# A change to a kernel

A Trainium2 kernel in raw Bass. Each change is traced through the code before it is run; then its result is given, and at the end why.

## The inputs

From the reference program:

~~~python
kernel_name = 'mk_xattn_ffn_d4_seqx_r4_0bbb23'
~~~

The reference program's inputs, by name, type and shape:

~~~text
x: float32 [4, 512, 256]
ctx_768: float32 [4, 64, 192]
L0_xattn_w_q: float32 [256, 1024]
L0_xattn_w_k: float32 [192, 1024]
L0_xattn_w_v: float32 [192, 1024]
L0_xattn_w_out: float32 [1024, 256]
L0_xattn_b_out: float32 [256]
L0_ffn_W1: float32 [256, 1024]
L0_ffn_b1: float32 [1024]
L0_ffn_A1: float32 [3, 256, 8]
L0_ffn_B1: float32 [3, 8, 1024]
L0_ffn_R1: float32 [256, 3]
L0_ffn_W2: float32 [1024, 256]
L0_ffn_b2: float32 [256]
L0_ffn_A2: float32 [3, 1024, 8]
L0_ffn_B2: float32 [3, 8, 256]
L0_ffn_R2: float32 [1024, 3]
L1_xattn_Wq: float32 [256, 256]
L1_xattn_bq: float32 [256]
L1_xattn_Wk: float32 [256, 192]
L1_xattn_bk: float32 [256]
L1_xattn_Wv: float32 [256, 192]
L1_xattn_bv: float32 [256]
L1_xattn_Wo: float32 [256, 256]
L1_xattn_bo: float32 [256]
L1_ffn_w1: float32 [1024, 256]
L1_ffn_conv_w: float32 [1024, 1, 3]
L1_ffn_conv_b: float32 [1024]
L1_ffn_w2: float32 [256, 1024]
L2_xattn_Wq: float32 [256, 256]
L2_xattn_bq: float32 [256]
L2_xattn_Wk: float32 [192, 256]
L2_xattn_bk: float32 [256]
L2_xattn_Wv: float32 [192, 256]
L2_xattn_bv: float32 [256]
L2_xattn_W1: float32 [256, 512]
L2_xattn_b1: float32 [512]
L2_xattn_W2: float32 [512, 256]
L2_xattn_b2: float32 [256]
L2_ffn_Wqkv: float32 [6, 256, 3072]
L2_ffn_q_scale: float32 [6, 64]
L2_ffn_k_scale: float32 [6, 64]
L2_ffn_Wo: float32 [6, 1024, 256]
L2_ffn_ln_g: float32 [6, 256]
L2_ffn_ln_b: float32 [6, 256]
L2_ffn_W1: float32 [6, 256, 1364]
L2_ffn_b1: float32 [6, 1364]
L2_ffn_W2: float32 [6, 682, 256]
L2_ffn_b2: float32 [6, 256]
L3_xattn_Wq: float32 [256, 256]
L3_xattn_bq: float32 [256]
L3_xattn_Wk: float32 [192, 256]
L3_xattn_bk: float32 [256]
L3_xattn_Wv: float32 [192, 256]
L3_xattn_bv: float32 [256]
L3_xattn_Wo: float32 [256, 256]
L3_xattn_bo: float32 [256]
L3_xattn_scale: float32 [1]
L3_ffn_routing_W: float32 [8, 256]
L3_ffn_expert_bias: float32 [8]
L3_ffn_sW1: float32 [256, 128]
L3_ffn_sb1: float32 [128]
L3_ffn_sW2: float32 [128, 256]
L3_ffn_sb2: float32 [256]
L3_ffn_rW1: float32 [8, 256, 128]
L3_ffn_rb1: float32 [8, 128]
L3_ffn_rW2: float32 [8, 128, 256]
L3_ffn_rb2: float32 [8, 256]
~~~

## The kernel

This version passes the check below. Parts that the changes do not touch are left out, as marked.

~~~python
from contextlib import ExitStack
import concourse.bass as bass
from concourse import mybir
F32 = mybir.dt.float32
BF16 = mybir.dt.bfloat16
F32R = mybir.dt.float32r
ALU = mybir.AluOpType
ACT = mybir.ActivationFunctionType
AX = mybir.AxisListType
P = 128
B = 4
T = 512
# ... lines 13 to 15 left out
KEYS = 64
# ... lines 17 to 20 left out
def upper(x):
    names = "abcd"[:len(x.shape) - 2]
    last = " ".join(names)
    return x.bitcast(BF16).rearrange(f"p {last} (n half) -> p {last} n half", half=2)[(slice(None),) * (len(x.shape)) + (1,)]
# ... lines 25 to 29 left out
    def __init__(self, sem, per, ahead=0):
        self.sem, self.per, self.ahead = sem, per, ahead
    def at(self, it, k=0):
        return it * self.per + k + self.ahead
# ... lines 34 to 45 left out
class Section:
# ... lines 47 to 49 left out
    def sb(self, name, shape, dt=F32):
        return self.ctx.enter_context(self.nc.sbuf_tensor(f"{self.name}_{name}", shape, dt))
    def sig(self, name, per=1, ahead=0):
        sem = self.ctx.enter_context(self.nc.semaphore(f"{self.name}_{name}"))
        self.numbers.append(sem.num)
# ... lines 55 to 61 left out
class LayerNorm:
    def __init__(self, s, K, ps, squares=None, banks=(0, 1)):
        self.K, self.ps = K, ps
# ... lines 65 to 69 left out
        self.mean_ready = s.sig("mean_ready")
        self.centered_ready = s.sig("centered_ready")
        self.squares_ready = s.sig("squares_ready")
        self.var_ready = s.sig("var_ready")
        self.log_ready = s.sig("log_ready")
        self.rstd_ready = s.sig("rstd_ready")
        self.xn_ready = s.sig("xn_ready")
    def pe_mean(self, pe, x_of):
        for k in range(KD):
            ins = pe.matmul(self.ps[:, self.mean_bank, :], self.K.mean[:, :], x_of(k), start=k == 0, stop=k == KD - 1)
        ins.then_inc(self.mean_ready.sem, 1)
    def pe_var(self, pe, it):
        pe.wait_ge(self.squares_ready.sem, self.squares_ready.at(it, 1))
        for k in range(KD):
            ins = pe.matmul(self.ps[:, self.var_bank, :], self.K.mean[:, :], self.sq[:, k, :], start=k == 0, stop=k == KD - 1)
        ins.then_inc(self.var_ready.sem, 1)
    def dve_center(self, dve, it, x_all_of):
        dve.wait_ge(self.mean_ready.sem, self.mean_ready.at(it, 1))
        mean = self.ps[:, self.mean_bank:self.mean_bank + 1, :].broadcast_to([P, KD, T])
        dve.tensor_tensor(self.xc[:, :, :], x_all_of, mean, ALU.subtract).then_inc(self.centered_ready.sem, 1)
    def dve_scale(self, dve, it):
        dve.wait_ge(self.rstd_ready.sem, self.rstd_ready.at(it, 1))
        rstd = self.rstd[:, :].rearrange("p (a t) -> p a t", a=1).broadcast_to([P, KD, T])
        dve.tensor_tensor(self.xn[:, :, :], self.xc[:, :, :], rstd, ALU.mult).then_inc(self.xn_ready.sem, 1)
    def act_squares(self, act, it):
        act.wait_ge(self.centered_ready.sem, self.centered_ready.at(it, 1))
        act.activation(self.sq[:, :, :], self.xc[:, :, :], ACT.Square).then_inc(self.squares_ready.sem, 1)
    def act_rstd(self, act, it):
        act.wait_ge(self.var_ready.sem, self.var_ready.at(it, 1))
        act.activation(self.rstd[:, :], self.ps[:, self.var_bank, :], ACT.Ln, bias=self.K.eps[:, :]).then_inc(self.log_ready.sem, 1)
        act.wait_ge(self.log_ready.sem, self.log_ready.at(it, 1))
        act.activation(self.rstd[:, :], self.rstd[:, :], ACT.Exp, scale=-0.5).then_inc(self.rstd_ready.sem, 1)
def cross_attention(nc, K, name, H, hd, w, scale=1.0, scale_in=None, ffn=None):
    A = H * hd
    NC = A // P
    nh = P // hd
    NP = H // 2
    CB = nh * KEYS
    CH = H * KEYS // BANK
    VB = -(-A // BANK)
    VW = min(BANK, A)
    OW = 2 * (hd + 1)
    WIDE = NT * OW > BANK
# ... lines 113 to 119 stand in the diff
        ps = ctx.enter_context(nc.psum_tensor(f"{name}_ps", [P, 8, BANK], F32))
        ln = LayerNorm(s, K, ps, banks=(7, 7))
        wq = s.sb("wq", [P, KD, A])
        wk = s.sb("wk", [P, 2, A])
        wv = s.sb("wv", [P, 2, A])
        wo = s.sb("wo", [P, NC, D]) if not ffn else None
        w1 = s.sb("w1", [P, NC, 2 * D]) if ffn else None
        w2 = s.sb("w2", [P, HF, D]) if ffn else None
        b1 = s.sb("b1", [P, HF]) if ffn else None
        biased = w["bq"] is not None
        bq = s.sb("bq", [P, NC]) if biased else None
        bk = s.sb("bk", [P, NC]) if biased else None
        bv = s.sb("bv", [P, NC]) if biased else None
        bo = s.sb("bo", [P, KD])
        qscale = s.sb("qscale", [P, 1]) if scale_in is not None else None
# ... lines 135 to 145 stand in the diff
        hid = s.sb("hid", [P, HF, T]) if ffn else None
        qTu = qT[:, :, :, :].bitcast(BF16).rearrange("p u c (t half) -> p u c t half", half=2)[:, :, :, :, 1]
        kblku = kblk[:, :, :, :, :].bitcast(BF16).rearrange("p b c j (n half) -> p b c j n half", half=2)[:, :, :, :, :, 1]
        kv_loaded, loaded = s.sig("wk_wv_loaded"), s.sig("weights_loaded")
        ctx_loaded, vclear = s.sig("ctx_loaded"), s.sig("vblk_cleared")
        k_ready, k_taken = s.sig("k_ready", KF), s.sig("kblk_ready", KF)
        v_ready, v_taken = s.sig("v_ready"), s.sig("vblk_ready")
        q_ready, q_taken = s.sig("q_ready", NC), s.sig("q_taken", NC)
        s_ready, s_max = s.sig("scores_ready", NT * CH), s.sig("scores_maxed", NT * CH)
        mt_ready, mt_taken = s.sig("max_turned"), s.sig("max_taken")
        st_ready, p_ready = s.sig("scoresT_ready", NP), s.sig("prob_ready", NP)
        o_ready, rec_ready, o_norm = s.sig("out_ready", NP), s.sig("recip_ready", NP), s.sig("out_normed", NP)
        ot_ready, ot_taken = s.sig("outT_ready", NC), s.sig("outT_taken", NC)
        h_ready, h_taken = s.sig("hid_ready", 4), s.sig("hid_taken", 4)
        y_ready, x_done = s.sig("y_ready"), s.sig("x_done")
        block = s.block()
        n_loads = [0]
        def heads(b):
# ... lines 164 to 176 stand in the diff
            else:
                main = [("turn", b, 0), ("turn", b, 1)]
                for c in range(NC):
                    main.append(("out", b, c))
                    if c + 2 < NC:
                        main.append(("turn", b, c + 2))
            chunks = [("chunk", b + 1, n) for n in range(NT * CH)] if b + 1 < B else []
            norm = [("mean", b + 2), ("var", b + 2), ("scale", b + 2)] if b + 2 < B else []
            order = chunks[:2] + main[:1] + norm[:1]
            chunks, main = chunks[2:], main[1:]
            for i, piece in enumerate(main):
                done, more = len(chunks) * i // len(main), len(chunks) * (i + 1) // len(main)
                order += chunks[done:more]
                if i == len(main) // 2:
                    order += norm[1:2]
                order.append(piece)
            order += norm[2:3]
            if b + 1 < B:
                order += [("exact", b + 1, 0), ("maxturn", b + 1)]
            return order + [("update", b)]
        lead = [("mean", 0)]
        for n in range(KF):
            lead.append(("key", 0, n))
        lead.append(("var", 0))
        for b in range(B):
            lead.append(("val_in", b))
        lead += [("scale", 0)] + [("query", 0, c) for c in range(NC)] + [("mean", 1)]
        lead += [("chunk", 0, n) for n in range(NT * CH)]
        lead += [("var", 1), ("exact", 0, 0), ("maxturn", 0), ("scale", 1)]
        order = lead
        for b in range(B):
            order = order + heads(b) + tail(b)
        @block.sync
        def _(sp):
            def load(dst, src):
                n_loads[0] += 16
                sp.dma_start(dst, src).then_inc(loaded.sem, 16)
            for half in range(2):
                for k, rows in CK:
                    sp.dma_start(ctx2[0:rows, k, :, half, :], w["ctxT"][k * P:k * P + rows, :].rearrange("p (b n) -> p b n", b=B))\
                        .then_inc(ctx_loaded.sem, 16)
            for dst, src in ((wk, w["wk"]), (wv, w["wv"])):
                sp.dma_start(dst[:, 0, :], src[0:P, :]).then_inc(kv_loaded.sem, 16)
# ... lines 220 to 225 left out
            if scale_in is not None:
                load(qscale[:, :], scale_in.rearrange("(a n) -> a n", a=1).broadcast_to([P, 1]))
# ... lines 228 to 237 left out
        def _(pe):
# ... lines 239 to 242 left out
            def key(n):
                if n == 0:
                    pe.wait_ge(ctx_loaded.sem, 64)
                    pe.wait_ge(kv_loaded.sem, 64)
                if n >= 2:
                    pe.wait_ge(k_taken.sem, n - 1)
                for i in range(KC):
                    c = n * KC + i
                    for k, rows in CK:
                        ins = pe.matmul(ps[:, 2 + n % 2, i * B * KEYS:(i + 1) * B * KEYS], wk[0:rows, k, c * P:(c + 1) * P],
                                        ctx2[0:rows, k, :, 0, :], start=k == 0, stop=k == 1)
                ins.then_inc(k_ready.sem, 1)
            def val_in(b):
                if b:
                    pe.wait_ge(v_taken.sem, v_taken.at(b))
                for n in range(VB):
                    for k, rows in CK:
                        ins = pe.matmul(ps[:, 5 + n, 0:VW], ctx2[0:rows, k, b, :, :], wv[0:rows, k, n * VW:(n + 1) * VW],
                                        start=k == 0, stop=k == 1)
                ins.then_inc(v_ready.sem, 1)
            def query(b, c):
                if c == 0:
                    pe.wait_ge(ln.xn_ready.sem, ln.xn_ready.at(b, 1))
                    if b == 0:
                        pe.wait_ge(loaded.sem, n_loads[0])
                        pe.wait_ge(k_taken.sem, KF)
                if c >= 2:
                    pe.wait_ge(q_taken.sem, q_taken.at(b, c - 1))
                for k in range(KD):
                    ins = pe.matmul(ps[:, 2 + c % 2, :], wq[:, k, c * P:(c + 1) * P], ln.xn[:, k, :],
                                    start=k == 0, stop=k == KD - 1)
                ins.then_inc(q_ready.sem, 1)
            def chunk(b, n):
                if n == 0:
                    pe.wait_ge(q_taken.sem, q_taken.at(b, NC))
                    if b:
                        pe.wait_ge(o_norm.sem, o_norm.at(b - 1, NP))
                if n >= 2:
                    pe.wait_ge(s_max.sem, s_max.at(b, n - 1))
                t, at = n // CH, n % CH * BANK // CB
                for i in range(BANK // CB):
                    ins = pe.matmul(ps[:, n % 2, i * CB:(i + 1) * CB], qTu[:, b % 2, at + i, t * P:(t + 1) * P],
                                    kblku[:, b, at + i, :, :], start=True, stop=True)
                ins.then_inc(s_ready.sem, 1)
            def exact(b, j):
# ... lines 288 to 304 stand in the diff
                pe.wait_ge(ln.log_ready.sem, min(B, b + 2))
                for t in range(NT):
                    ins = pe.transpose(ps[0:H, 7, t * P:(t + 1) * P], mtok[:, t, :], K.ident[:, :])
                ins.then_inc(mt_ready.sem, 1)
            def value(b, j):
                pe.wait_ge(p_ready.sem, p_ready.at(b, j + 1))
                behind = 1 if WIDE else 2
                if j >= behind:
# ... lines 313 to 319 stand in the diff
                    pe.wait_ge(o_norm.sem, o_norm.at(b, NP))
                    if b + 1 < B:
                        pe.wait_ge(q_taken.sem, q_taken.at(b + 1, NC))
                if c >= 2:
                    pe.wait_ge(ot_taken.sem, ot_taken.at(b, c - 1))
                for t in range(NT):
                    ins = pe.transpose(ps[:, 2 + c % 2, t * P:(t + 1) * P], otok[:, t, c * P:(c + 1) * P], K.ident[:, :])
                ins.then_inc(ot_ready.sem, 1)
            def out(b, c):
                pe.wait_ge(ot_taken.sem, ot_taken.at(b, c + 1))
                for m in range(KD):
                    ins = pe.matmul(ps[:, Y_BANKS[m], :], wo[:, c, m * P:(m + 1) * P], oT[:, c, :],
                                    start=c == 0, stop=c == NC - 1)
                if c == NC - 1:
                    ins.then_inc(y_ready.sem, 1)
            def up(b, f):
                if f == 0:
                    pe.wait_ge(ot_taken.sem, ot_taken.at(b, NC))
                if f >= 2:
                    pe.wait_ge(h_taken.sem, h_taken.at(b, f - 1))
                for c in range(NC):
                    ins = pe.matmul(ps[:, 2 + f % 2, :], w1[:, c, f * P:(f + 1) * P], oT[:, c, :],
                                    start=c == 0, stop=c == NC - 1)
                ins.then_inc(h_ready.sem, 1)
            def down(b, f):
                pe.wait_ge(h_taken.sem, h_taken.at(b, f + 1))
                for m in range(KD):
                    ins = pe.matmul(ps[:, Y_BANKS[m], :], w2[:, f, m * P:(m + 1) * P], hid[:, f, :],
                                    start=f == 0, stop=f == HF - 1)
                if f == HF - 1:
                    ins.then_inc(y_ready.sem, 1)
            for what, b, *at in order:
                if what == "mean":
                    mean(b)
                elif what == "var":
                    ln.pe_var(pe, b)
                elif what == "key":
                    key(*at)
                elif what == "val_in":
                    val_in(b)
                elif what == "query":
                    query(b, *at)
                elif what == "chunk":
                    chunk(b, *at)
                elif what == "exact":
                    exact(b, *at)
                elif what == "shift":
                    shift(b, *at)
                elif what == "maxturn":
                    maxturn(b)
                elif what == "value":
                    value(b, *at)
                elif what == "turn":
                    turn(b, *at)
                elif what == "out":
                    out(b, *at)
                elif what == "up":
                    up(b, *at)
                elif what == "down":
# ... lines 379 to 387 stand in the diff
                dve.wait_ge(k_ready.sem, n + 1)
                if n == 0:
                    dve.wait_ge(loaded.sem, n_loads[0])
                for i in range(KC):
                    c = n * KC + i
                    keys = ps[:, 2 + n % 2, i * B * KEYS:(i + 1) * B * KEYS].rearrange("p (b n) -> p b n", b=B)
                    for j in range(nh):
                        if biased:
                            ins = dve.tensor_scalar(kblk[:, :, c, j, :], keys, bk[:, c:c + 1], K.rows(hd, j), ALU.add, ALU.mult)
                        else:
                            ins = dve.tensor_scalar(kblk[:, :, c, j, :], keys, K.rows(hd, j), None, ALU.mult)
                ins.then_inc(k_taken.sem, 1)
            def query(b, c):
                dve.wait_ge(q_ready.sem, q_ready.at(b, c + 1))
                if scale_in is not None:
                    dve.tensor_scalar(qT[:, b % 2, c, :], ps[:, 2 + c % 2, :], bq[:, c:c + 1], qscale[:, 0:1],
                                      ALU.add, ALU.mult).then_inc(q_taken.sem, 1)
                else:
                    dve.tensor_scalar(qT[:, b % 2, c, :], ps[:, 2 + c % 2, :], bq[:, c:c + 1], None,
                                      ALU.add).then_inc(q_taken.sem, 1)
            def chunk(b, n):
                dve.wait_ge(s_ready.sem, s_ready.at(b, n + 1))
                at = n % CH * (BANK // KEYS)
                dve.tensor_reduce(mtok[:, n // CH, at:at + BANK // KEYS], ps[:, n % 2, :].rearrange("p (h n) -> p h n", n=KEYS),
                                  AX.X, ALU.max).then_inc(s_max.sem, 1)
            def value(b, j):
                dve.wait_ge(o_ready.sem, o_ready.at(b, j + 1))
                tiles = NT // 2 if WIDE else NT
                parts = [ps[:, a, 0:tiles * OW].rearrange("p (t g e) -> p t g e", t=tiles, g=2)
                         for a in ((0, 1) if WIDE else (j % 2,))]
                for a, part in enumerate(parts):
                    ins = dve.reciprocal(rec[:, j % 2, a * tiles:(a + 1) * tiles, :], part[:, :, :, hd])
                ins.then_inc(rec_ready.sem, 1)
                dve.wait_ge(rec_ready.sem, rec_ready.at(b, j + 1))
                for a, part in enumerate(parts):
                    at = slice(a * tiles, (a + 1) * tiles)
                    r = rec[:, j % 2, at, :].rearrange("p t (g e) -> p t g e", e=1)
                    to = otok[:, at, 2 * j * hd:2 * (j + 1) * hd].rearrange("p t (g e) -> p t g e", g=2)
                    ins = dve.tensor_tensor(to, part[:, :, :, 0:hd], r.broadcast_to([P, tiles, 2, hd]), ALU.mult)
                ins.then_inc(o_norm.sem, 1)
            def update(b):
                dve.wait_ge(y_ready.sem, y_ready.at(b, 1))
                for m in range(KD):
                    xm = K.x[:, m, b, 1:T + 1]
                    ins = dve.scalar_tensor_tensor(out=xm, in0=ps[:, Y_BANKS[m], :], scalar=bo[:, m:m + 1], in1=xm,
                                                   op0=ALU.add, op1=ALU.add)
                ins.then_inc(x_done.sem, 1)
            for what, b, *at in order:
                if what == "mean":
                    ln.dve_center(dve, b, K.x[:, :, b, 1:T + 1])
                elif what == "scale":
                    ln.dve_scale(dve, b)
                elif what == "key":
                    key(*at)
                elif what == "query" and biased:
                    query(b, *at)
                elif what == "chunk":
# ... lines 445 to 451 stand in the diff
                    update(b)
        @block.scalar
        def _(act):
            act.preload_act_table_set("natural_log_exp_and_others")
            act.wait_ge(vclear.sem, 2)
            def val_in(b):
                act.wait_ge(v_ready.sem, v_ready.at(b, 1))
                for g in range(2):
                    half = slice(g * KEYS, (g + 1) * KEYS)
                    src = ps[half, 5:5 + VB, 0:VW].rearrange("p a (j g e) -> p (a j) g e", g=2, e=hd)
                    ins = act.activation(vblk[half, b, :, g * (hd + 1):g * (hd + 1) + hd], src[:, :, g, :], ACT.Copy)
                ins.then_inc(v_taken.sem, 1)
            def turn(b, c):
                act.wait_ge(ot_ready.sem, ot_ready.at(b, c + 1))
                if biased:
                    act.activation(oT[:, c, :], ps[:, 2 + c % 2, :], ACT.Identity, bias=bv[:, c:c + 1]).then_inc(ot_taken.sem, 1)
                else:
# ... lines 469 to 477 stand in the diff
                        act.wait_ge(q_ready.sem, q_ready.at(b - 1, NC))
                    ln.act_squares(act, b)
                elif what == "var":
                    ln.act_rstd(act, b)
                elif what == "val_in":
                    val_in(b)
                elif what == "query" and not biased:
                    c = at[0]
                    act.wait_ge(q_ready.sem, q_ready.at(b, c + 1))
                    act.activation(qT[:, b % 2, c, :], ps[:, 2 + c % 2, :], ACT.Copy).then_inc(q_taken.sem, 1)
                elif what == "shift":
                    exponential(b, *at)
                elif what == "turn":
                    turn(b, *at)
                elif what == "up":
                    f = at[0]
                    act.wait_ge(h_ready.sem, h_ready.at(b, f + 1))
                    act.activation(hid[:, f, :], ps[:, 2 + f % 2, :], ACT.Relu, bias=b1[:, f:f + 1]).then_inc(h_taken.sem, 1)
def enter_inner_stream(nc, K, saved):
    with ExitStack() as ctx:
        s = Section(nc, ctx, "enter")
        ps = ctx.enter_context(nc.psum_tensor("enter_ps", [P, 8, BANK], F32))
        ln = LayerNorm(s, K, ps)
        x_saved, x_done = s.sig("x_saved"), s.sig("x_done", ahead=1)
        block = s.block()
        @block.sync
        def _(sp):
            for k in range(KD):
                sp.dma_start(saved[k * P:(k + 1) * P, :].rearrange("p (b t) -> p b t", b=B), K.x[:, k, :, 1:T + 1])\
                    .then_inc(x_saved.sem, 16)
            sp.wait_ge(x_saved.sem, 16 * KD)
        @block.tensor
        def _(pe):
            with pe.Fori(0, B) as it:
                pe.wait_ge(x_done.sem, x_done.at(it))
                ln.pe_mean(pe, lambda k: K.x[:, k, bass.ds(it, 1), 1:T + 1])
                ln.pe_var(pe, it)
        @block.scalar
        def _(act):
            act.preload_act_table_set("natural_log_exp_and_others")
            with act.Fori(0, B) as it:
                ln.act_squares(act, it)
# ... lines 520 to 534 left out
        before = s.sb("x_before", [P, KD, B, T])
# ... lines 536 to 548 left out
def bitnet(nc, K, a):
# ... lines 550 to 552 left out
    with ExitStack() as ctx:
        s = Section(nc, ctx, "l1f")
        ps = ctx.enter_context(nc.psum_tensor("l1f_ps", [P, 8, BANK], F32))
# ... lines 556 to 661 left out
        def _(dve):
# ... lines 663 to 678 left out
            with dve.Fori(0, B) as it:
# ... lines 680 to 699 left out
                scales(slice(0, NT), ps[:, 2:4, :].rearrange("p a (t n) -> p (a t) n", n=D))
# ... lines 701 to 716 left out
                for t in range(NT):
# ... lines 718 to 720 left out
                    scales(slice(t, t + 1), src)
# ... lines 722 to 733 left out
        def _(act):
            act.wait_ge(loaded.sem, loaded.per)
            act.wait_ge(wm_ready.sem, 1)
            with act.Fori(0, B) as it:
# ... lines 738 to 740 left out
                def spread(n):
                    act.wait_ge(sb_ready.sem, sb_ready.at(it, n + 1))
                    act.activation(step_b[:, :], ps[:, 6, :], ACT.Copy, scale=wmean[:, n:n + 1]).then_inc(sb_taken.sem, 1)
# ... lines 744 to 755 left out
def experts(nc, K, a):
    E, HID = 8, 128
    N = E + 1
    with ExitStack() as ctx:
        s = Section(nc, ctx, "l3f")
        ps = ctx.enter_context(nc.psum_tensor("l3f_ps", [P, 8, BANK], F32))
# ... lines 762 to 769 left out
        before = s.sb("index_before", [P, E * E])
# ... lines 771 to 793 left out
        def _(sp):
            for dst, src in ((rw[:, :, :], a["L3_ffn_routing_W"].rearrange("(k p) n -> p k n", p=P)),
                             (rbias[:, :], a["L3_ffn_expert_bias"].rearrange("(o n) -> o n", o=1).broadcast_to([P, E])),
                             (before[:, :], a["index_before"].rearrange("(o n) -> o n", o=1).broadcast_to([P, E * E])),
# ... lines 798 to 858 left out
        def _(dve):
            x_done.raise_ahead(dve)
            with dve.Fori(0, B) as it:
# ... lines 862 to 866 left out
                bias = rbias[:, :].rearrange("p (o e) -> p o e", o=1).broadcast_to([P, NT, E])
# ... lines 868 to 882 left out
                for t in range(NT):
                    row = sp_[:, t, :].rearrange("p (o j) -> p o j", o=1).broadcast_to([P, E, E])
                    col = sp_[:, t, :].rearrange("p (e o) -> p e o", o=1).broadcast_to([P, E, E])
# ... lines 886 to 888 left out
                tri = before[:, :].rearrange("p (o n) -> p o n", o=1).broadcast_to([P, NT, E * E])
# ... lines 890 to 908 left out
        def _(act):
            with act.Fori(0, B) as it:
# ... lines 911 to 915 left out
                act.activation(ex[:, :, :], ex[:, :, :], ACT.Exp).then_inc(explog_ready.sem, 1)
# ... lines 917 to 931 left out
def local_transformer(nc, K, a):
    DEPTH, H, hd, W = 6, 16, 64, 64
    INNER = H * hd
    NP = H // 2
    HALF = hd // 2
    F = 682
    NF = -(-F // P)
    FR = F - (NF - 1) * P
# ... lines 940 to 945 left out
    with ExitStack() as ctx:
        s = Section(nc, ctx, "l2f")
        ps = ctx.enter_context(nc.psum_tensor("l2f_ps", [P, 8, BANK], F32))
# ... lines 949 to 951 left out
        wo = s.sb("wo", [P, NP, D])
# ... lines 953 to 960 left out
        qks = s.sb("qk_scales", [P, 2, hd])
        tab = s.sb("rotary", [P, 2, 2, NT, hd])
# ... lines 963 to 974 left out
        qT = s.sb("qT", [P, NP, T])
        kT = s.sb("kT", [P, NP, W + T])
# ... lines 977 to 983 left out
        prob = tok[:, 0:4 * T].rearrange("p (b n) -> p b n", b=2)
# ... lines 985 to 993 left out
        qkv_blocks = [("L2_ffn_Wqkv", wqkv, wqkv_low, P, slice(k, k + 1), slice(n * BANK, (n + 1) * BANK))
                      for k in range(KD) for n in range(3 * INNER // BANK)]
        ffn_blocks = [("L2_ffn_W1", w1, w1_low, P, slice(k, k + 1), slice(lo, min(lo + BANK, 2 * F)))
                      for k in range(KD) for lo in range(0, 2 * F, BANK)]
        ffn_blocks += [("L2_ffn_W2", w2, w2_low, P, slice(f, min(f + 2, NF - 1)), slice(0, D)) for f in range(0, NF - 1, 2)]
        ffn_blocks += [("L2_ffn_W2", w2, w2_low, FR, slice(NF - 1, NF), slice(0, D))]
# ... lines 1000 to 1009 left out
        s_ready, s_max = s.sig("scores_ready", NP), s.sig("scores_maxed", H)
        p_ready, sum_done, rec_ready, p_norm = s.sig("prob_ready", H), s.sig("prob_summed", H), s.sig("recip_ready", H), s.sig("prob_normed", H)
        pt_ready, pt_taken = s.sig("prob_turned", NP), s.sig("probT_ready", NP)
        o_ready, o_taken = s.sig("out_ready", NP), s.sig("outT_ready", NP)
# ... lines 1014 to 1020 left out
        def steps(qkv, ffn):
            if not qkv:
                order = ["mean", "var", ("xn", 0), ("xn", 1), ("up", 0)]
                for f in range(1, NF):
                    order += [("up", f), ("down", f - 1)]
                return order + [("down", NF - 1)]
# ... lines 1027 to 1032 left out
            order = []
            for t in range(NT):
                for i in range(6):
                    order.append(("project", t, i))
                    if (t, i) in turns:
                        order.append(("turn", *turns[t, i]))
                    if i == 5:
                        order.append(("norm", t))
                    if ffn:
                        order += between.get((t, i), [])
            last = [("turn", NT - 1, j) for j in range(4)]
            return order + last[0:2] + ["scores"] + ([("down", 5)] if ffn else []) + last[2:4]
# ... lines 1045 to 1052 left out
        def _(sp):
            def load_block(l, n, block, loaded, split):
                name, _, _, rows, chunks, columns = block
                if n >= SLOTS:
                    sp.wait_ge(split.sem, split.at(l, 2 * (n - SLOTS) + 2))
                source = a[name][bass.ds(l, 1), chunks.start * P:(chunks.stop - 1) * P + rows, columns]
                width = (chunks.stop - chunks.start) * (columns.stop - columns.start)
                to = slots[0:rows, n % SLOTS, 0:width].rearrange("p (c n) -> p c n", c=chunks.stop - chunks.start)
                sp.dma_start(to, source.rearrange("l (c p) n -> p (l c) n", p=rows)).then_inc(loaded[n % SLOTS].sem, 16)
# ... lines 1062 to 1067 left out
            with sp.Fori(0, DEPTH) as l:
# ... lines 1069 to 1072 left out
                for n, name in enumerate(("L2_ffn_q_scale", "L2_ffn_k_scale")):
                    sp.dma_start(qks[:, n, :], a[name][one, :].broadcast_to([P, hd])).then_inc(tab_loaded.sem, 16)
# ... lines 1075 to 1100 left out
        def _(pe):
# ... lines 1102 to 1109 left out
            def project(nxt, t, i):
# ... lines 1111 to 1113 left out
                for k in range(KD):
                    tokens, columns = slice(t * P, (t + 1) * P), slice(u * BANK, (u + 1) * BANK)
# ... lines 1116 to 1134 left out
            def scores(it, p):
                if p == 1:
                    pe.wait_ge(qk_taken.sem, qk_taken.at(it, 16))
                if p >= 2:
                    pe.wait_ge(p_ready.sem, p_ready.at(it, 2 * p - 2))
                if p == NP // 2:
# ... lines 1141 to 1145 left out
                for w in range(NW):
                    for a2 in range(2):
                        rows = slice(a2 * hd, (a2 + 1) * hd)
                        blocks = kT[rows, p, :].rearrange("r (b n) -> r b n", n=W)
                        keys = blocks[:, w:w + 2, :] if w % 2 else blocks[:, (1 if w == 0 else w + 1):(None if w == 0 else w - 1):-1, :]
                        out = ps[(w % 2) * W:(w % 2 + 1) * W, 2 * (p % 2) + a2, (w // 2) * P:(w // 2 + 1) * P]
                        ins = pe.matmul(out, qT[rows, p, w * W:(w + 1) * W], keys, start=False, stop=w >= NW - 2)
                ins.then_inc(s_ready.sem, 1)
            def attention(it):
                def turn_prob(p):
# ... lines 1156 to 1159 left out
                    for a2 in range(2):
                        pe.wait_ge(p_norm.sem, p_norm.at(it, 2 * p + a2 + 1))
                        for t in range(NT):
                            n = a2 * NT + t
                            ins = pe.transpose(ps[:, 4 + a2, t * P:(t + 1) * P], prob[:, p % 2, n * P:(n + 1) * P],
                                               K.ident[:, :])
                    ins.then_inc(pt_ready.sem, 1)
                def values(p):
# ... lines 1168 to 1174 left out
                    for w in range(NW):
                        for a2 in range(2):
                            ins = pe.matmul(ps[a2 * hd:(a2 + 1) * hd, 6, w * W:(w + 1) * W],
                                            vw[:, w, (2 * p + a2) * hd:(2 * p + a2 + 1) * hd],
                                            probT[p % 2][:, a2, w * W:(w + 1) * W], start=w == 0, stop=w == NW - 1)
                    ins.then_inc(o_ready.sem, 1)
                def project_out(p, m):
# ... lines 1182 to 1184 left out
                    return pe.matmul(ps[:, Y_BANK[m], :], wo[:, p, m * P:(m + 1) * P], qT[:, p, :],
                                     start=p == 0, stop=p == NP - 1)
                for i in range(NP):
                    if i + 1 < NP:
# ... lines 1189 to 1195 left out
                pe.wait_ge(p_ready.sem, p_ready.at(it, 2 * NP - 2))
                for p in range(4):
                    project_out(p, 1)
                turn_prob(NP - 1)
                project_out(4, 1)
                values(NP - 2)
                project_out(5, 0)
                project_out(5, 1)
                values(NP - 1)
# ... lines 1205 to 1208 left out
            def up(it, f):
                rows = P if f < NF - 1 else FR
# ... lines 1211 to 1215 left out
                for half in (1, 0):
                    for k in range(KD):
                        columns = slice(half * F + f * P, half * F + f * P + rows)
                        ins = split_matmul(pe, ps[0:rows, 1 - half, :], (w1[:, k, columns], w1_low[:, k, columns]),
                                           (xn[:, k, :], xn_low[:, k, :]), start=k == 0, stop=k == KD - 1)
                ins.then_inc(up_ready.sem, 1)
            def down(it, f):
                rows = P if f < NF - 1 else FR
                pe.wait_ge(g_ready.sem, g_ready.at(it, f + 1))
                for m in range(KD):
                    columns = slice(m * P, (m + 1) * P)
                    ins = split_matmul(pe, ps[:, 4 + m, :], (w2[0:rows, f, columns], w2_low[0:rows, f, columns]),
                                       (g[0:rows, f % 2, :], g_low[0:rows, f % 2, :]), start=f == 0, stop=f == NF - 1)
# ... lines 1229 to 1259 left out
        def _(dve):
# ... lines 1261 to 1267 left out
            def scale_tables(l):
                dve.wait_ge(tab_loaded.sem, tab_loaded.at(l, tab_loaded.per))
                for n in range(2):
                    for trig, lo, hi in ((0, 0, hd), (1, HALF, hd), (1, 0, HALF)):
                        at = slice(0, hd) if trig == 0 else slice(HALF - lo, hd - lo)
                        part = tab[:, n, trig, :, at]
                        ins = dve.tensor_tensor(part, part, qks[:, n:n + 1, lo:hi].broadcast_to([P, NT, hi - lo]), ALU.mult)
# ... lines 1275 to 1277 left out
            def split_block(l, n, block, loaded, done):
                _, w, low, rows, chunks, columns = block
                w, low = w[0:rows, chunks, columns], low[0:rows, chunks, columns]
                c, width = w.shape[1], w.shape[2]
                raw = slots[0:rows, n % SLOTS, 0:c * width].rearrange("p (c n) -> p c n", c=c)
# ... lines 1283 to 1294 left out
            def rotate(nxt, t, u):
# ... lines 1296 to 1300 left out
                part = ps[:, bank, :].rearrange("p (h d) -> p h d", d=hd)
                cos = tab[:, u // 2, 0, t:t + 1, :].broadcast_to([P, 8, hd])
                if t >= 2 and u == 0:
                    dve.wait_ge(turned.sem, turned.at(nxt, 4 * (t - 1)))
                to = qk_tok[:, t % 2, u * BANK:(u + 1) * BANK].rearrange("p (h d) -> p h d", d=hd)
# ... lines 1306 to 1308 left out
                sin = tab[:, u // 2, 1, t:t + 1, :].rearrange("p a (g d) -> p a g d", g=2).broadcast_to([P, 8, 2, HALF])
                dve.tensor_tensor(sn, swapped, sin, ALU.mult).then_inc(qk_taken.sem, 1)
                dve.tensor_reduce(ss[:, t % 2, u, :], sq[:, n % 2, :].rearrange("p (h d) -> p h d", d=hd),
# ... lines 1312 to 1316 left out
            def normalise(it, h):
                dve.wait_ge(p_ready.sem, p_ready.at(it, h + 1))
                tiles = prob[:, h // 2 % 2, h % 2 * T:(h % 2 + 1) * T].rearrange("p (n k) -> p n k", k=P)
# ... lines 1320 to 1323 left out
                r = den[:, h % 4, :].rearrange("p (n e) -> p n e", e=1).broadcast_to([P, NT, P])
                dve.tensor_tensor(tiles, tiles, r, ALU.mult).then_inc(p_norm.sem, 1)
            def attention(it, nxt, qkv_of=None):
                dve.wait_ge(turned.sem, turned.at(it, 16))
                dve.sem_inc(tok_free.sem, 1)
                for h in range(H):
# ... lines 1330 to 1332 left out
                    if h + 2 < H:
# ... lines 1334 to 1342 left out
            def rest(it, nxt):
                if nxt is not None:
                    dve.wait_ge(tab_ready.sem, tab_ready.at(nxt // B, 1))
                for name, *at in map(step, steps(nxt is not None, it is not None)):
                    if name == "project" and UNITS[at[1]] < 4:
                        rotate(nxt, at[0], UNITS[at[1]])
                    elif name == "norm":
# ... lines 1350 to 1352 left out
                        dve.tensor_tensor(sums, sums, floor[:, :].broadcast_to([P, 32]), ALU.max).then_inc(clamped.sem, 1)
# ... lines 1354 to 1362 left out
                    elif name == "xn":
# ... lines 1364 to 1369 left out
                        bias = gb[:, 1, k:k + 1].broadcast_to([P, T])
# ... lines 1371 to 1378 left out
                    elif name == "up":
                        f = at[0]
                        rows = P if f < NF - 1 else FR
                        dve.wait_ge(up_ready.sem, up_ready.at(it, f + 1))
                        dve.wait_ge(gate_ready.sem, gate_ready.at(it, f + 1))
                        dve.scalar_tensor_tensor(out=gate[0:rows, :], in0=ps[0:rows, 1, :], scalar=b1[0:rows, 0, f:f + 1],
                                                 in1=gate[0:rows, :], op0=ALU.add, op1=ALU.mult).then_inc(hidden.sem, 1)
                        dve.wait_ge(hidden.sem, hidden.at(it, f + 1))
                        high(g[0:rows, f % 2, :], gate[0:rows, :]).then_inc(g_high.sem, 1)
                        dve.wait_ge(g_high.sem, g_high.at(it, f + 1))
                        dve.tensor_tensor(g_low[0:rows, f % 2, :], gate[0:rows, :], g[0:rows, f % 2, :], ALU.subtract)\
# ... lines 1390 to 1416 left out
        def _(pool):
            def rest(nxt):
                for t in range(NT):
# ... lines 1420 to 1426 left out
                    for u in (turn_unit(t, j) for j in range(4)):
                        view = qk_tok[:, t % 2, u * BANK:(u + 1) * BANK].rearrange("p (h d) -> p h d", d=hd)
                        r = rn[:, t % 2, u, :].rearrange("p (h e) -> p h e", e=1).broadcast_to([P, 8, hd])
                        pool.tensor_tensor(view, view, r, ALU.mult).then_inc(tok_ready.sem, 1)
            def split_block(l, n, block, loaded, done):
                _, w, low, rows, chunks, columns = block
                w, low = w[0:rows, chunks, columns], low[0:rows, chunks, columns]
                c, width = w.shape[1], w.shape[2]
                raw = slots[0:rows, n % SLOTS, 0:c * width].rearrange("p (c n) -> p c n", c=c)
                pool.wait_ge(loaded[n % SLOTS].sem, loaded[n % SLOTS].at(l, 16 * (n // SLOTS + 1)))
                unit = K.one[0:rows, 0:1].rearrange("p (c n) -> p c n", c=1).broadcast_to([rows, c, width])
# ... lines 1438 to 1453 left out
        def _(act):
# ... lines 1455 to 1467 left out
            def norm(nxt, t):
                act.wait_ge(clamped.sem, clamped.at(nxt, t + 1))
                act.activation(rn[:, t % 2, :, :], ss[:, t % 2, :, :], ACT.Ln, scale=2.0 ** SHIFT).then_inc(logn.sem, 1)
                act.wait_ge(logn.sem, logn.at(nxt, t + 1))
                act.activation(rn[:, t % 2, :, :], rn[:, t % 2, :, :], ACT.Exp, scale=-0.5, bias=eps_norm[:, :])\
                    .then_inc(rn_ready.sem, 1)
            def turn(nxt, t, j):
# ... lines 1475 to 1478 left out
                if u < 2:
                    dst = qT[:, at:at + 4, t * P:(t + 1) * P]
# ... lines 1481 to 1483 left out
            def exponentials(it, p):
                for a2 in range(2):
# ... lines 1486 to 1489 left out
                    for t in range(NT):
                        ins = act.activation(prob[:, p % 2, (a2 * NT + t) * P:(a2 * NT + t + 1) * P],
                                             ps[:, h % 4, t * P:(t + 1) * P], ACT.Exp, bias=negmax[:, h % 4, t:t + 1])
                    ins.then_inc(p_ready.sem, 1)
            def attention(it):
                def take_turned(p):
                    act.wait_ge(pt_ready.sem, pt_ready.at(it, p + 1))
                    if p >= 2:
                        act.wait_ge(o_ready.sem, o_ready.at(it, p - 1))
                    act.activation(probT[p % 2][:, :, :], ps[:, 4:6, :], ACT.Copy).then_inc(pt_taken.sem, 1)
                def take_out(p):
                    act.wait_ge(o_ready.sem, o_ready.at(it, p + 1))
                    act.activation(qT[:, p, :], ps[:, 6, :], ACT.Copy).then_inc(o_taken.sem, 1)
                for i in range(1, NP + 2):
                    if i < NP:
                        exponentials(it, i)
                    if i <= NP:
# ... lines 1507 to 1509 left out
            def rest(it, nxt):
                gelu_last = False
                for name, *at in map(step, steps(nxt is not None, it is not None)):
# ... lines 1513 to 1525 left out
                    elif name == "xn":
                        k = at[0]
                        act.wait_ge(scaled.sem, scaled.at(it, k + 1))
                        act.activation(xn[:, k, :].bitcast(F32R), ln.xc[:, k, :], ACT.Identity, bias=gb[:, 1, k:k + 1],
                                       scale=gb[:, 0, k:k + 1]).then_inc(xn_high.sem, 1)
                    elif name == "up":
                        f = at[0]
                        rows = P if f < NF - 1 else FR
# ... lines 1534 to 1536 left out
                        act.activation(gate[0:rows, :], ps[0:rows, 0, :], ACT.Gelu, bias=b1[0:rows, 1, f:f + 1])\
# ... lines 1538 to 1551 left out
def mole(nc, K, a):
# ... lines 1553 to 1557 left out
    with ExitStack() as ctx:
        s = Section(nc, ctx, "l0f")
        ps = ctx.enter_context(nc.psum_tensor("l0f_ps", [P, 8, BANK], F32))
# ... lines 1561 to 1634 left out
        def _(dve):
            x_done.raise_ahead(dve)
            with dve.Fori(0, B) as it:
# ... lines 1638 to 1642 left out
                for n in range(2):
                    tiles = ps[:, 2, 0:NT * TS].rearrange("p (t n) -> p t n", n=TS)
                    def wide(v):
                        return v.rearrange("p (t e) -> p t e", e=1).broadcast_to([P, NT, E])
# ... lines 1647 to 1654 left out
                    for t in range(NT):
                        gates = e[:, t, :].rearrange("p (e r) -> p e r", r=1).broadcast_to([P, E, R])
# ... lines 1657 to 1667 left out
        def _(act):
            act.preload_act_table_set("natural_log_exp_and_others")
            with act.Fori(0, B) as it:
# ... lines 1671 to 1673 left out
                for n in range(2):
                    act.wait_ge(e_in.sem, e_in.at(it, n + 1))
                    act.activation(e[:, :, :], e[:, :, :], ACT.Exp).then_inc(e_ready.sem, 1)
# ... lines 1677 to 1683 left out
def shape_constants():
    import numpy as np
    c = {"ident": np.eye(128, dtype=np.float32)}
    rows = [(np.arange(128) // hd == j) for hd in (64, 32, 16) for j in range(128 // hd)]
    c["headrows"] = np.stack(rows, 1).astype(np.float32)
    c["index_before"] = (np.arange(8)[None, :] < np.arange(8)[:, None]).astype(np.float32).reshape(-1)
    c["pick"] = np.repeat(np.eye(8, dtype=np.float32), 128, 1).reshape(8, 1024)
    at, key = np.arange(64)[:, None], np.arange(64)[None, :]
    own, before = np.where(key <= at, 0.0, -1e30), np.where(key >= at, 0.0, -1e30)
    odd = np.concatenate([before, own], 1)
    tiles = [np.concatenate([np.concatenate([own, before if t else np.full((64, 64), -1e30)], 1), odd], 0) for t in range(4)]
# ... lines 1695 to 1702 left out
    scale = (base[None, :].astype(np.float64) ** power[:, None]).astype(f)
    cos, sin = np.cos(freqs.astype(np.float64)).astype(f), np.sin(freqs.astype(np.float64)).astype(f)
    tables = []
    for sc in (f(8.0) * scale, f(1.0) / scale):
        tables.append(np.concatenate([cos * sc, cos * sc], 1))
        tables.append(np.concatenate([-sin * sc, sin * sc], 1))
# ... lines 1709 to 1711 left out
class Constants:
    def __init__(self, nc, ctx):
        def sb(name, shape, dt=F32):
            return ctx.enter_context(nc.sbuf_tensor(name, shape, dt))
# ... lines 1716 to 1718 left out
        self.one = sb("one", [P, 1])
# ... lines 1720 to 1722 left out
        self.negident = sb("negident", [16, 16], BF16)
        self.masks = sb("masks", [P, T], BF16)
    def neg_of_head(self, h):
        return self.negident[:, h:h + 1].broadcast_to([16, P])
    def rows(self, hd, j):
        at = {64: 0, 32: 2, 16: 6}[hd] + j
        return self.headrows[:, at:at + 1]
def load_constants(nc, K, a):
    with ExitStack() as ctx:
# ... lines 1732 to 1748 left out
        def _(dve):
# ... lines 1750 to 1755 left out
            dve.tensor_scalar(K.negident[:, :], K.ident[0:16, 0:16], -1.0, None, ALU.mult)
# ... lines 1757 to 1768 left out
def program(nc, a, out, stop=8):
    with ExitStack() as ctx:
        K = Constants(nc, ctx)
# ... lines 1772 to 1774 left out
        stages = [
            lambda: cross_attention(nc, K, "l0x", 16, 64, dict(
                ctxT=a["ctxT"], wq=a["L0_xattn_w_q"], wk=a["L0_xattn_w_k"], wv=a["L0_xattn_w_v"], wo=a["L0_xattn_w_out"],
                bo=a["L0_xattn_b_out"], bq=no), scale=64 ** -0.5),
            lambda: mole(nc, K, a),
            lambda: cross_attention(nc, K, "l1x", 8, 32, dict(
                ctxT=a["ctxT"], wq=a["L1_xattn_Wq"], wk=a["L1_xattn_Wk"], wv=a["L1_xattn_Wv"], wo=a["L1_xattn_Wo"],
                bq=a["L1_xattn_bq"], bk=a["L1_xattn_bk"], bv=a["L1_xattn_bv"], bo=a["L1_xattn_bo"]), scale=32 ** -0.5),
            lambda: bitnet(nc, K, a),
            lambda: cross_attention(nc, K, "l2x", 16, 16, dict(
                ctxT=a["ctxT"], wq=a["L2_xattn_Wq"], wk=a["L2_xattn_Wk"], wv=a["L2_xattn_Wv"], w1=a["L2_xattn_W1"],
                w2=a["L2_xattn_W2"], b1=a["L2_xattn_b1"], bq=a["L2_xattn_bq"], bk=a["L2_xattn_bk"],
                bv=a["L2_xattn_bv"], bo=a["L2_xattn_b2"]), scale=16 ** -0.5, ffn=True),
# ... lines 1788 to 1798 left out
def kernel(**inputs):
# ... lines 1800 to 1805 left out
    for name, value in inputs.items():
        value = _np.asarray(value)
        if name == "x":
            arrays["xT"] = _np.ascontiguousarray(value.reshape(-1, value.shape[-1]).T)
        elif name == "ctx_768":
            flat = value.reshape(-1, value.shape[-1]).T
            arrays["ctxT"] = _np.concatenate([flat, _np.zeros((256 - flat.shape[0], flat.shape[1]), f32)])
        elif name.startswith("L1_xattn_W") or name in ("L1_ffn_w1", "L1_ffn_w2", "L3_ffn_routing_W"):
            arrays[name] = _np.ascontiguousarray(value.T)
        elif value.ndim == 1 and value.size % 128 == 0:
            arrays[name] = _np.ascontiguousarray(value.reshape(-1, 128).T)
        else:
            arrays[name] = _np.ascontiguousarray(value)
# ... lines 1819 to 1824 left out
    columns = lambda v: v.reshape(v.shape[0], -1, 128).transpose(0, 2, 1)
# ... lines 1826 to 1839 left out
~~~

## The check

Each version is built for the chip and then run in the instruction-level simulator with its race detector on. The run must end, and the outputs must be finite and agree with the reference within bounds. A version can fail by a data race, a semaphore race, a deadlock, NaN or inf, wrong values, a read of memory that it has not written, or a refusal by the build. The simulator fills memory that was never written with NaN and refuses most reads of bytes that still belong to an earlier tile.

## Change 1, to the kernel above

~~~diff
--- before.py
+++ after.py
@@ -113,7 +113,7 @@
     KF = NC * B * KEYS // BANK
     KC = NC // KF
     HF = 4 if ffn else 0
-    ST_BANKS = (6, 4, 5)
+    ST_BANKS = (6, 7, 4, 5)
     Y_BANKS = (4, 5)
     with ExitStack() as ctx:
         s = Section(nc, ctx, name)
@@ -135,11 +135,11 @@
         ctx2 = s.sb("ctx", [P, 2, B, 2, KEYS])
         kblk = s.sb("kblk", [P, B, NC, nh, KEYS])
         vblk = s.sb("vblk", [P, B, NP, OW])
-        negpair = s.sb("negpair", [16, 16, KEYS], BF16)
+        negpair = s.sb("negpair", [P, 16, KEYS], BF16)
         qT = s.sb("qT", [P, 2, NC, T])
         mtok = s.sb("max_by_token", [P, NT, H])
-        mT = s.sb("max_by_head", [H, T], BF16)
-        prob = s.sb("prob", [P, 2, T])
+        mT = s.sb("max_by_head", [P, T], BF16)
+        prob = s.sb("prob", [P, 4, T])
         rec = s.sb("recip", [P, 2, NT, 2])
         otok = s.sb("out_by_token", [P, NT, A])
         oT = s.sb("outT", [P, NC, T])
@@ -164,13 +164,16 @@
             order = [("shift", b, 0)]
             pieces = [("query", b + 1, c) for c in range(NC)] if b + 1 < B else []
             for j in range(NP):
-                if j + 1 < NP:
-                    order += [("exact", b, j + 1), ("shift", b, j + 1)]
+                if j == 0:
+                    order += [("exact", b, 1), ("shift", b, 1)]
+                elif j % 2 == 0:
+                    order += [("exact", b, j), ("exact", b, j + 1), ("shift", b, j), ("shift", b, j + 1)]
+                if j % 2 == 0 and j:
+                    order += [("value", b, j - 2), ("value", b, j - 1)]
                 share = len(pieces) * (j + 1) // NP - len(pieces) * j // NP
                 start = len(pieces) * j // NP
                 order += pieces[start:start + share]
-                order.append(("value", b, j))
-            return order
+            return order + [("value", b, NP - 2), ("value", b, NP - 1)]
         def tail(b):
             if ffn:
                 main = [("turn", b, 0), ("turn", b, 1)] + [("up", b, f) for f in range(HF)] + [("down", b, f) for f in range(HF)]
@@ -288,17 +291,20 @@
                 if j == 0:
                     if b == 0:
                         pe.wait_ge(v_taken.sem, B)
-                elif j <= 2:
+                elif j == 1:
+                    pe.wait_ge(mt_taken.sem, mt_taken.at(b, 1))
+                elif j <= 3:
                     if b:
                         pe.wait_ge(x_done.sem, x_done.at(b - 1, 1))
                 else:
-                    pe.wait_ge(p_ready.sem, p_ready.at(b, j - 2))
+                    pe.wait_ge(p_ready.sem, p_ready.at(b, j - 3))
                 c, h = 2 * j // nh, 2 * j % nh
-                pe.matmul(ps[:, ST_BANKS[j % 3], :], kblk[:, b, c, h:h + 2, :], qT[:, b % 2, c, :], start=True, stop=False)
+                rows = slice(h * hd, (h + 2) * hd)
+                pe.matmul(ps[:, ST_BANKS[j % 4], :], kblk[rows, b, c, h:h + 2, :], qT[rows, b % 2, c, :], start=True, stop=False)
             def shift(b, j):
                 if j == 0:
                     pe.wait_ge(mt_taken.sem, mt_taken.at(b, 1))
-                pe.matmul(ps[:, ST_BANKS[j % 3], :], negpair[0:H, 2 * j:2 * j + 2, :], mT[:, :], start=False, stop=True)\
+                pe.matmul(ps[:, ST_BANKS[j % 4], :], negpair[:, 2 * j:2 * j + 2, :], mT[:, :], start=False, stop=True)\
                     .then_inc(st_ready.sem, 1)
             def maxturn(b):
                 pe.wait_ge(s_max.sem, s_max.at(b, NT * CH))
@@ -313,7 +319,7 @@
                     pe.wait_ge(o_norm.sem, o_norm.at(b, j + 1 - behind))
                 for t in range(NT):
                     out = ps[:, t // 2, t % 2 * OW:(t % 2 + 1) * OW] if WIDE else ps[:, j % 2, t * OW:(t + 1) * OW]
-                    ins = pe.matmul(out, prob[:, j % 2, t * P:(t + 1) * P], vblk[:, b, j, :], start=True, stop=True)
+                    ins = pe.matmul(out, prob[:, j % 4, t * P:(t + 1) * P], vblk[:, b, j, :], start=True, stop=True)
                 ins.then_inc(o_ready.sem, 1)
             def turn(b, c):
                 if c == 0:
@@ -379,9 +385,11 @@
                     down(b, *at)
         @block.vector
         def _(dve):
-            dve.memset(vblk[:, :, :, :], 0.0).then_inc(vclear.sem, 1)
-            dve.tensor_copy(negpair[:, :, :], K.negident[:, :].rearrange("h (j e) -> h j e", e=1).broadcast_to([16, 16, KEYS]))
+            dve.memset(vblk[:, :, :, :], 0.0)
+            dve.memset(mT[:, :], 0.0)
+            dve.memset(negpair[:, :, :], 0.0).then_inc(vclear.sem, 1)
             dve.wait_ge(vclear.sem, 1)
+            dve.tensor_copy(negpair[0:16, :, :], K.negident[:, :].rearrange("h (j e) -> h j e", e=1).broadcast_to([16, 16, KEYS]))
             dve.memset(vblk[0:KEYS, :, :, hd:hd + 1], 1.0)
             dve.memset(vblk[KEYS:P, :, :, OW - 1:OW], 1.0).then_inc(vclear.sem, 1)
             def key(n):
@@ -445,7 +453,7 @@
                     chunk(b, *at)
                 elif what == "maxturn":
                     dve.wait_ge(mt_ready.sem, mt_ready.at(b, 1))
-                    dve.tensor_copy(mT[:, :], ps[0:H, 7, :]).then_inc(mt_taken.sem, 1)
+                    dve.tensor_copy(mT[0:H, :], ps[0:H, 7, :]).then_inc(mt_taken.sem, 1)
                 elif what == "value":
                     value(b, *at)
                 elif what == "update":
@@ -469,9 +477,9 @@
                     act.activation(oT[:, c, :], ps[:, 2 + c % 2, :], ACT.Copy).then_inc(ot_taken.sem, 1)
             def exponential(b, j):
                 act.wait_ge(st_ready.sem, st_ready.at(b, j + 1))
-                if j >= 2:
-                    act.wait_ge(o_ready.sem, o_ready.at(b, j - 1))
-                act.activation(prob[:, j % 2, :], ps[:, ST_BANKS[j % 3], :], ACT.Exp, scale=scale).then_inc(p_ready.sem, 1)
+                if j >= 4:
+                    act.wait_ge(o_ready.sem, o_ready.at(b, j - 3))
+                act.activation(prob[:, j % 4, :], ps[:, ST_BANKS[j % 4], :], ACT.Exp, scale=scale).then_inc(p_ready.sem, 1)
             for what, b, *at in order:
                 if what == "mean":
                     if b:
~~~

### Trace

1. The hunks, in order.
   - `ST_BANKS` grows from (6,4,5) to (6,7,4,5).
   - `negpair` and `mT` go to 128 partitions; `prob` goes from 2 to 4 slots.
   - `heads` is reordered: scores by pairs, values one pair behind.
   - `exact` has new waits, a row slice of `kblk`/`qT` and bank `j % 4`.
   - `shift` contracts all 128 rows of `negpair`/`mT`.
   - `value` reads `prob[:, j % 4]`.
   - The vector prologue clears `vblk`, `mT` and `negpair` before one increment.
   - The maxturn copy writes `mT[0:H]`.
   - `exponential` uses 4 slots and waits `o_ready` at `j - 3`.

2. Bank 7 is shared with `LayerNorm(..., banks=(7, 7))` and with the max transposes. Could `exact(b,1)` overwrite the maxima before they are copied? It waits `mt_taken.at(b,1)`, which the copy out of `ps[0:H, 7, :]` raises. Could a layer norm still be using the bank? `maxturn(b)` waits `log_ready >= min(B, b+2)`, so every mean and variance up to iteration b+1 has been read by then. The next writer is `mean(b+2)` in `tail(b)` where b+2 < B, and `maxturn(b+1)` at b=2. The last bank 7 score is j=5 with NP=8, or j=1 with NP=4. `value(b, NP-1)` on the same queue has waited `p_ready.at(b, NP)`, which follows that exponential. Bank 7 is ordered on both sides.

3. Banks 6, 4 and 5.
   - j=2 and j=3 write 4 and 5, the `Y_BANKS`; `elif j <= 3` waits `x_done.at(b-1,1)`, raised after update has read both.
   - At b=0, `val_in` used bank 5 upward. `exact(0,0)` waits `v_taken >= 4` and stands earlier on the queue.
   - j=4 waits `p_ready.at(b,1)`, so exponential 0 has left bank 6. j=7 waits `p_ready.at(b,4)`, so exponential 3 has left bank 5.
   - `out(b,0)` or `down` comes after `value(b,NP-1)`, hence after every exponential.
   - `exact(b+1,0)` in the tail takes bank 6 after the same wait.

4. The `prob` slots: exponential j=4 overwrites slot 0 and waits `o_ready.at(b,1)`, so value 0 has read it. j=7 waits 4, so value 3 is done. Across b, exponential (b+1,0) follows `st_ready` from a shift issued after all values of b. The Trainium skill says matmuls start and complete in program order, so that increment covers the earlier reads.

5. The emitted order for NP=8 is: shift 0, exact 1, shift 1; at j=2 exact 2,3, shift 2,3, value 0,1; at j=4 exact 4,5, shift 4,5, value 2,3; at j=6 exact 6,7, shift 6,7, value 4,5; then value 6,7. For NP=4 it ends after value 0,1 and value 2,3. Every index occurs once and in rising order, so the counts of `st_ready`, `p_ready`, `o_ready` and `o_norm` keep their meaning.

6. Can the order deadlock? Exponentials 4 and 5 need values 0 and 1, issued at j=2, ahead of exact 4. Exact 4 and 5 need exponentials 0 and 1, whose shifts came first. Exponentials 6 and 7 need values 2 and 3, issued at j=4. In wide mode `value(b,1)` needs `o_norm` 1, which the vector queue reaches after value 0. `query(b+1,c)` for c>=2 needs `q_taken` of c-1. The consumer walks the same list, and its preceding exponentials or values depend only on earlier list entries. `xn_ready` for b+1 comes from the lead or from `tail(b-1)`. No cycle appears.

7. Does the row slice keep all of the contraction? `kblk[:, :, c, j, :]` is multiplied by `K.rows(hd, j)`, one only on rows j*hd to (j+1)*hd. Blocks h and h+1 are nonzero only on h*hd to (h+2)*hd, which is the slice. For hd=64, h=0 gives rows 0:128. For hd=32, h is 0 or 2, giving 0:64 and 64:128. For hd=16, h in 0,2,4,6 gives starts 0, 32, 64, 96 with 32 rows. The Trainium skill lists 0/32/64/96 as the start partitions that a tile position matches, and both operands start alike. The dropped products were zeros.

8. Row tiles and PSUM: the Trainium skill warns that different row tiles must not write one bank at once. `exact 2` and `exact 3` on different rows go to banks 4 and 5; pairs 4/5 take 6 and 7, pairs 6/7 take 4 and 5. Then `shift` writes the same bank as its `exact`. Can these overlap? The shift spans all 128 rows, so it shares the exact's row group and is not a disjoint row tile running beside it. Each bank has one open group: `start=True` in exact, `start=False` in shift, with nothing else written to that bank between them. For j=0, maxturn, mean and the rest of the tail touch banks other than 6.

9. `shift` with 128 rows: who writes rows 16 to 127? `dve.memset(negpair, 0.0)` and `dve.memset(mT, 0.0)` do. Rows 0:16 of `negpair` receive the negative identity after `wait_ge(vclear, 1)`, and `mT[0:H]` the maxima. With H=8, `mT` rows 8:16 stay zero and the columns used stop at head 7. The extra terms are 0 times 0, finite. PE first reads after `mt_taken`, which the vector engine raises after all of these.

10. Do the first two memsets lack an increment that later writes need? The increment sits on the third memset of the same engine; the Trainium skill calls the VectorE queue strict FIFO and says a completion increment fires when the instruction finishes. So the wait at 1 comes after all three, before the ones go into `vblk`. The scalar engine's wait at 2 sits on the last memset, and `vclear` still has exactly two increments.

11. `mT` reuse: the copy for b+1 waits `mt_ready`, raised by transposes queued after the last shift of b. No shift still reads it.

12. Space: `negpair` and `mT` widen only in partitions, whose bytes are already reserved on all 128. `prob` adds 2*512*4 = 4096 bytes per partition. With D of 256, the l0x tensors plus norm and `x` come to roughly 180 KB against about 208 KiB.

13. Weighing: the riskiest new access is bank 7 as a score bank. It is closed by `pe.wait_ge(mt_taken.sem, mt_taken.at(b, 1))` before and by the last value's `p_ready` wait after. The remaining doubt is the 32-row float32 tile at partition 96, which the stated start positions allow. The forecast is that the check is passed.

Verdict before the run: it passes the check (chance of passing: 83 in 100).

### Result

The version passed the check. It also gave the right result on a Trainium2 chip.

## Why change 1 passed

A near version failed with a data race:

~~~text
PsumBankConflict: PSUM bank conflict (core 0): PE WRITE(l2x_ps) and the earlier PE WRITE(l2x_ps) both use PSUM bank 7, partitions 0-31, and nothing orders them: the earlier instruction is PE instruction #1788 and engine PE is only synchronized with PE instructions through #1786. PSUM collision: two Tensor Engine matmuls from different row tiles (stationary operands at SBUF partitions 32 and 0, tiling mode 32x128) write the same PSUM bank quadrant (partitions 0-127 and 0-127) without ordering. The PE array runs different row tiles of one tiling mode concurrently; on trn2 this is NRT error 1004 (PSUM_COLLISION) at 4 or more fp32 columns per matmul and silently wrong sums at 1-2 columns.
[cut]
~~~

From that version to this one:

~~~diff
--- before.py
+++ after.py
@@ -136,8 +136,8 @@
         kblk = s.sb("kblk", [P, B, NC, nh, KEYS])
         vblk = s.sb("vblk", [P, B, NP, OW])
-        negpair = s.sb("negpair", [16, 16, KEYS], BF16)
+        negpair = s.sb("negpair", [P, 16, KEYS], BF16)
         qT = s.sb("qT", [P, 2, NC, T])
         mtok = s.sb("max_by_token", [P, NT, H])
-        mT = s.sb("max_by_head", [H, T], BF16)
+        mT = s.sb("max_by_head", [P, T], BF16)
         prob = s.sb("prob", [P, 4, T])
         rec = s.sb("recip", [P, 2, NT, 2])
@@ -305,5 +305,5 @@
                 if j == 0:
                     pe.wait_ge(mt_taken.sem, mt_taken.at(b, 1))
-                pe.matmul(ps[:, ST_BANKS[j % 4], :], negpair[0:H, 2 * j:2 * j + 2, :], mT[:, :], start=False, stop=True)\
+                pe.matmul(ps[:, ST_BANKS[j % 4], :], negpair[:, 2 * j:2 * j + 2, :], mT[:, :], start=False, stop=True)\
                     .then_inc(st_ready.sem, 1)
             def maxturn(b):
@@ -386,7 +386,9 @@
         @block.vector
         def _(dve):
-            dve.memset(vblk[:, :, :, :], 0.0).then_inc(vclear.sem, 1)
-            dve.tensor_copy(negpair[:, :, :], K.negident[:, :].rearrange("h (j e) -> h j e", e=1).broadcast_to([16, 16, KEYS]))
+            dve.memset(vblk[:, :, :, :], 0.0)
+            dve.memset(mT[:, :], 0.0)
+            dve.memset(negpair[:, :, :], 0.0).then_inc(vclear.sem, 1)
             dve.wait_ge(vclear.sem, 1)
+            dve.tensor_copy(negpair[0:16, :, :], K.negident[:, :].rearrange("h (j e) -> h j e", e=1).broadcast_to([16, 16, KEYS]))
             dve.memset(vblk[0:KEYS, :, :, hd:hd + 1], 1.0)
             dve.memset(vblk[KEYS:P, :, :, OW - 1:OW], 1.0).then_inc(vclear.sem, 1)
@@ -452,5 +454,5 @@
                 elif what == "maxturn":
                     dve.wait_ge(mt_ready.sem, mt_ready.at(b, 1))
-                    dve.tensor_copy(mT[:, :], ps[0:H, 7, :]).then_inc(mt_taken.sem, 1)
+                    dve.tensor_copy(mT[0:H, :], ps[0:H, 7, :]).then_inc(mt_taken.sem, 1)
                 elif what == "value":
                     value(b, *at)
~~~

The place that could most easily have broken is the second matmul of each score group. `exact` now takes only `kblk[rows, b, c, h:h + 2, :]`, and in the `l2x` stage (hd=16) those rows are 32 long, starting at 0, 32, 64 or 96. `shift` then adds into the same bank, `ST_BANKS[j % 4]`, and for every j above 0 no semaphore orders the two.

The near version kept `negpair[0:H, ...]` against a 16-row `mT`, so its shift sat at partition 0 in the first row tile. For j=1 the exact sits at partition 32 and both write bank 7. The message names that: stationary operands "at SBUF partitions 32 and 0", tiling mode 32x128, bank 7, so the pair is an exact at partition 32 (j=1, or j=5 with the same rows and bank) and its shift. The rule is in the message and in the Trainium skill's PSUM page: different row tiles of one tiling mode must not write the same bank quadrant at the same time, and software must order them.

Here `negpair[:, 2 * j:2 * j + 2, :]` and `mT[:, :]` span 128 partitions, so the shift covers every row group and is not another row tile of the 32x128 mode. The added rows contribute zero because `dve.memset(mT[:, :], 0.0)` and `dve.memset(negpair[:, :, :], 0.0)` ran first.

The trace in hindsight. The forecast was right. Step 8 decided it: it raised the row-tile question and closed it with the 128-row shift; step 9 showed that the extra rows are written zeros. The space total in step 12 rested partly on left-out lines (D, the `LayerNorm` buffers), and the order in step 5 leaves out the entries of `order += pieces[start:start + share]`, which do not alter the order of the rest. The result settles the doubt left in step 13 about the 32-row tile at partition 96, in the simulator and on the chip, and shows that no race or deadlock was found in the new order.

To carry over. When a matmul in an accumulation group is narrowed to a slice of the contraction rows, check that the other matmuls into the same bank are not in a different row tile: one that spans all 128 partitions passed here, one at partition 0 did not.
